# DLRM tower: embedding lookups, pairwise feature products and a three-layer MLP

A Trainium2 kernel in raw Bass, and a series of changes to it. Each change is traced through the code, then its result is given.

The kernel handles 512 samples as four tiles of 128. Seven short tables are looked up as one-hot matmuls in four phases, each table split into a high and a low F32R part, while the other nineteen tables are fetched by indirect DMA, transposed on the tensor engine and copied into `feat_T`. For each tile `gram` multiplies the features of four samples at a time, `pick` copies the wanted products from PSUM into `pairs`, and 21 further products come from `direct_pairs` on the vector engine and are placed on the spare partitions of `pairs`. Layer 1 multiplies `pairs` by `w1_pair`, whose rows the sync engine loads to the partitions of their products, and two more layers give `y_sb`. The engines run separate streams ordered by counting semaphores such as `rows_in`, `bank_full`, `bank_copied`, `onehot_used` and `gram_done`.

## The inputs

The reference program's inputs, by name, type and shape:

~~~text
r_dense_features: float32 [512, 128]
ids: int32 [512, 26]
tbl_0: float32 [125000, 128]
tbl_1: float32 [12500, 128]
tbl_2: float32 [12500, 128]
tbl_3: float32 [1250, 128]
tbl_4: float32 [1250, 128]
tbl_5: float32 [1250, 128]
tbl_6: float32 [1250, 128]
tbl_7: float32 [1250, 128]
tbl_8: float32 [1000, 128]
tbl_9: float32 [1000, 128]
tbl_10: float32 [12500, 128]
tbl_11: float32 [1250, 128]
tbl_12: float32 [12500, 128]
tbl_13: float32 [1000, 128]
tbl_14: float32 [12500, 128]
tbl_15: float32 [1000, 128]
tbl_16: float32 [1000, 128]
tbl_17: float32 [1000, 128]
tbl_18: float32 [12500, 128]
tbl_19: float32 [1000, 128]
tbl_20: float32 [12500, 128]
tbl_21: float32 [1000, 128]
tbl_22: float32 [12500, 128]
tbl_23: float32 [1250, 128]
tbl_24: float32 [1000, 128]
tbl_25: float32 [1250, 128]
W_top1: float32 [607, 512]
b_top1: float32 [512]
W_top2: float32 [512, 256]
b_top2: float32 [256]
W_top3: float32 [256, 1]
~~~

## The kernel

This version passes the check below.

~~~python
from contextlib import ExitStack
import concourse.bass as bass
from concourse import mybir
F32 = mybir.dt.float32
F32R = mybir.dt.float32r
I32 = mybir.dt.int32
ALU = mybir.AluOpType
ACT = mybir.ActivationFunctionType
P = 128
Q = 32
NSPARSE = 26
NF = NSPARSE + 1
NDIRECT = 7
NSLOT = NF - NDIRECT
GS = 4
GB = 8
HS = 2
ONEHOT = (9, 10, 14, 16, 17, 18, 20)
FETCH_RUNS = (((21, 22, 23, 24),), ((19,), (25, 26)), ((8, 11), (12, 13)), ((0, 1, 2, 3),), ((4, 5, 6, 7),),
              ((15,),))
GROUPS_AFTER_PHASE = ((0, 1), (2, 3), (4,), (5,))
GROUPS_AFTER = ((0,), (1, 2), (3,), (4,), (5,))
GROUPS_AFTER_LAST = ((), (0, 1), (2,), (3,), ())
LAST_GROUPS = (4, 5)
DIRECT_GROUP = 5
DIRECT_BETWEEN = 3
VEC_PHASE = 2
PADS = Q - NF
FETCH_GROUPS = tuple(tuple(n for run in group for n in run) for group in FETCH_RUNS)
FETCHED = tuple(n for group in FETCH_GROUPS for n in group if n > 0)
DIRECT = (0, *range(NSLOT + 1, NF))
DIRECT_PAIRS = tuple((i, j) for i in DIRECT for j in DIRECT if i < j)
def dlrm_tower(nc, dense, ids, ids_onehot, tables, w1, b1, w2, b2, w3, out):
    batch, _ = ids.shape
    nt = batch // P
    h1n = w1.shape[1]
    h2n = w2.shape[1]
    m1 = h1n // P
    m2 = h2n // P
    nc_pair = NSLOT // 4
    n_fg = len(FETCH_GROUPS)
    n_gb = P // GS // GB
    gram_rows = Q * (GS - 1) + NF
    n_direct = len(DIRECT_PAIRS)
    n_pairs = NF * (NF - 1) // 2
    direct_at = [(nc_pair - 1 - e // (4 * PADS), Q * (e // PADS % 4) + NF + e % PADS) for e in range(n_direct)]
    short = tables[ONEHOT[0] - 1].shape[0]
    n_full = short // P
    n_rest = short - n_full * P
    n_oc = n_full + 1
    nh = len(ONEHOT)
    n_phase = -(-nh // HS)
    n_products = 4
    n_stage, n_parts = 4, 2 * HS
    assert sorted(ONEHOT + FETCHED) == list(range(1, NF)) and n_rest > 0 and NSLOT % 4 == 0
    assert all(tables[n - 1].shape[0] == short for n in ONEHOT)
    assert all(n in FETCH_GROUPS[0] + FETCH_GROUPS[1] for n in DIRECT[1:]) and batch == 512
    assert n_direct == 4 * PADS + 1
    w1_loads = []
    row = P
    for c in range(nc_pair):
        w1_loads.append([c, slice(0, 3 * Q + 1, Q), row])
        row += 4
    direct_first = {(0, NSLOT + 1): row}
    row += NF - 1 - NSLOT
    for i in range(1, NSLOT + 1):
        p0 = Q * ((i - 1) % 4) + i + 1
        w1_loads.append([(i - 1) // 4, slice(p0, p0 + NF - 1 - i), row])
        row += NF - 1 - i
    direct_first[(NSLOT + 1, NSLOT + 2)] = row
    for e, pair in enumerate(DIRECT_PAIRS):
        c, p0 = direct_at[e]
        if pair in direct_first:
            row = direct_first[pair]
        if pair in direct_first or e % PADS == 0:
            w1_loads.append([c, slice(p0, p0 + 1), row])
        else:
            w1_loads[-1][1] = slice(w1_loads[-1][1].start, p0 + 1)
        row += 1
    with ExitStack() as ctx:
        def sb(name, shape, dt=F32):
            return ctx.enter_context(nc.sbuf_tensor(name, shape, dt))
        def ps(name, shape):
            return ctx.enter_context(nc.psum_tensor(name, shape, F32))
        def sem(name):
            return ctx.enter_context(nc.semaphore(name))
        idx = sb("idx", [P, nt * NSPARSE], I32)
        ident = sb("ident", [P, P])
        row_of = sb("row_of", [P, n_oc])
        ids_all = sb("ids_all", [P, 2, HS * batch], I32)
        onehot = sb("onehot", [P, n_oc, HS, batch], F32R)
        stage = sb("stage", [P, n_stage, n_oc * P])
        tbl_hi = sb("tbl_hi", [P, n_parts, n_oc * P], F32R)
        tbl_lo = sb("tbl_lo", [P, n_parts, n_oc * P], F32R)
        dense_sb = sb("dense_sb", [P, nt, P])
        rows = sb("rows", [P, 2, len(FETCHED), P])
        feat_T = sb("feat_T", [P, nt, P, Q])
        products = sb("products", [P, n_products, P])
        direct = sb("direct", [P, 2, P])
        pairs = sb("pairs", [P, 2, nc_pair, P])
        w1_pair = sb("w1_pair", [P, nc_pair, h1n])
        w1_dense = sb("w1_dense", [P, 2, h1n])
        w2_sb = sb("w2_sb", [P, m1, h2n])
        vec_rows = sb("vec_rows", [m1 + 2 * m2, P])
        vec_T = sb("vec_T", [P, m1 + 2 * m2])
        b1_sb = vec_T[:, 0:m1]
        b2_sb = vec_T[:, m1:m1 + m2]
        w3_sb = vec_T[:, m1 + m2:m1 + 2 * m2]
        h1_T = sb("h1_T", [P, m1, P])
        h2_T = sb("h2_T", [P, m2, P])
        y_sb = sb("y_sb", [P, nt])
        ps_feat = ps("ps_feat", [P, 2, 4, P])
        ps_gram = ps("ps_gram", [P, 2, GB, GS, Q])
        ps_onehot = ps_gram[:, :, :, :, :].rearrange("p v (h q) g i -> p v h (q g i)", h=HS)
        ps_h1 = ps("ps_h1", [P, m1, P])
        ps_h2 = ps("ps_h2", [P, 512])
        idx_in = sem("idx_in")
        ids_in = [sem(f"ids_in_{v}") for v in range(n_phase)]
        dense_in = sem("dense_in")
        table_in = [sem(f"table_in_{h}") for h in range(nh)]
        w1_in = sem("w1_in")
        wd_in = sem("wd_in")
        w2_in = sem("w2_in")
        vec_in = sem("vec_in")
        vec_tp = sem("vec_tp")
        vec_ready = sem("vec_ready")
        ident_zero = sem("ident_zero")
        ident_ready = sem("ident_ready")
        row_ready = sem("row_ready")
        stage_zero = sem("stage_zero")
        w1_zero = sem("w1_zero")
        pad_zero = sem("pad_zero")
        direct_zero = sem("direct_zero")
        wd_ready = sem("wd_ready")
        hi_ready = sem("hi_ready")
        lo_ready = sem("lo_ready")
        onehot_ready = sem("onehot_ready")
        onehot_used = sem("onehot_used")
        onehot_copied = sem("onehot_copied")
        rows_in = [[sem(f"rows_in_{t}_{k}") for k in range(n_fg)] for t in range(nt)]
        direct_mul = sem("direct_mul")
        direct_ready = sem("direct_ready")
        bank_full = [sem("bank0_full"), sem("bank1_full")]
        bank_copied = [sem("bank0_copied"), sem("bank1_copied")]
        gram_done = sem("gram_done")
        pairs_dve = sem("pairs_dve")
        pairs_act = sem("pairs_act")
        h1_mm = sem("h1_mm")
        h1_half = sem("h1_half")
        h1_ready = sem("h1_ready")
        h1_rest = sem("h1_rest")
        h2_mm = sem("h2_mm")
        h2_ready = sem("h2_ready")
        y_mm = sem("y_mm")
        y_ready = sem("y_ready")
        out_done = sem("out_done")
        def phase_tables(v):
            return min(HS, nh - HS * v)
        def fetched_count(k):
            return sum(n > 0 for n in FETCH_GROUPS[k])
        def rows_slot(n):
            return FETCHED.index(n)
        def row_of_sample(t, n):
            return dense_sb[:, t, :] if n == 0 else rows[:, t % 2, rows_slot(n), :]
        def bank_use(t, k):
            return len(range(k % 2, n_fg, 2)) * t + k // 2
        def copy_group(copy, t, k):
            at = 0
            for run in FETCH_RUNS[k]:
                step = run[1] - run[0] if len(run) > 1 else 1
                last = copy(feat_T[:, t, :, run[0]:run[-1] + 1:step].rearrange("d p n -> d n p"),
                            ps_feat[:, k % 2, at:at + len(run), :])
                at += len(run)
            return last
        def copy_onehot(copy, v, e):
            return copy(feat_T[:, :, :, ONEHOT[HS * v + e]],
                        ps_onehot[:, v % 2, e, :].rearrange("d (t p) -> d t p", p=P))
        def h1_at(t, m):
            if t == nt - 1 and m >= m1 // 2:
                return ps_feat[:, 0, m - m1 // 2, :]
            return ps_h1[:, m, :]
        def pick(copy, u, g, r):
            t, a = divmod(u, n_gb)
            src = ps_gram[Q * g:Q * g + NF, u % 2, :, g, r:NSLOT:4].rearrange("j q c -> j c q")
            p0 = GS * GB * a + g
            return copy(pairs[Q * r:Q * r + NF, t % 2, :, p0:p0 + GS * (GB - 1) + 1:GS], src)
        block = ctx.enter_context(nc.Block())
        @block.sync
        def _(sp):
            def load_ids(v):
                n = phase_tables(v) * batch
                sp.dma_start(ids_all[:, v % 2, 0:n], ids_onehot[:, HS * batch * v:HS * batch * v + n]
                             .to_broadcast([P, n])).then_inc(ids_in[v], 16)
            def load_w1(first, end):
                if first == 0:
                    sp.wait_ge(w1_zero, 1)
                for c, rows_at, row in w1_loads[first:end]:
                    n = len(range(rows_at.start, rows_at.stop, rows_at.step or 1))
                    sp.dma_start(w1_pair[rows_at, c, :], w1[row:row + n, :]).then_inc(w1_in, 16)
            sp.dma_start(idx[:, :], ids.rearrange("(p t) f -> p (t f)", t=nt)).then_inc(idx_in, 16)
            load_ids(0)
            sp.wait_ge(stage_zero, 1)
            for h, n in enumerate(ONEHOT):
                if h >= n_stage:
                    sp.wait_ge(lo_ready, h - n_stage + 1)
                tbl = tables[n - 1]
                sp.dma_start(stage[:, h % n_stage, 0:n_full * P],
                             tbl[0:n_full * P, :].rearrange("(p c) d -> p (c d)", p=P)).then_inc(table_in[h], 16)
                sp.dma_start(stage[0:n_rest, h % n_stage, n_full * P:],
                             tbl[n_full * P:, :]).then_inc(table_in[h], 16)
                if h == 1:
                    load_ids(1)
                    sp.dma_start(dense_sb[:, :, :], dense.rearrange("(p t) d -> p t d", t=nt)).then_inc(dense_in, 16)
                if h % HS == 1 and h // HS + 1 >= 2 and h // HS + 1 < n_phase:
                    v = h // HS + 1
                    sp.wait_ge(onehot_ready, n_oc * (v - 1))
                    load_ids(v)
                if h == n_stage + 1:
                    load_w1(0, len(w1_loads) // 2)
            sp.dma_start(vec_rows[0:m1, :], b1.rearrange("(m p) -> m p", p=P)).then_inc(vec_in, 16)
            sp.dma_start(vec_rows[m1:m1 + m2, :], b2.rearrange("(m p) -> m p", p=P)).then_inc(vec_in, 16)
            sp.dma_start(vec_rows[m1 + m2:, :], w3.rearrange("(m p) n -> m (p n)", p=P)).then_inc(vec_in, 16)
            load_w1(len(w1_loads) // 2, len(w1_loads))
            sp.dma_start(w1_dense[:, 0, :], w1[0:P, :]).then_inc(wd_in, 16)
            sp.dma_start(w1_dense[:, 1, :], w1[P + n_pairs:, :]).then_inc(wd_in, 16)
            sp.dma_start(w2_sb[:, :, :], w2.rearrange("(m p) n -> p m n", p=P)).then_inc(w2_in, 16)
            sp.wait_ge(y_ready, nt)
            sp.dma_start(out.rearrange("(p t) o -> p (t o)", t=nt), y_sb[:, :]).then_inc(out_done, 16)
            sp.wait_ge(out_done, 16)
        @block.gpsimd
        def _(pool):
            nc.gpsimd.iota(row_of[:, 0:n_full], [[1, n_full]], base=0, channel_multiplier=n_full,
                           allow_small_or_imprecise_dtypes=True).then_inc(row_ready, 1)
            nc.gpsimd.iota(row_of[:, n_full:n_oc], [[1, 1]], base=n_full * P, channel_multiplier=1,
                           allow_small_or_imprecise_dtypes=True).then_inc(row_ready, 1)
            nc.gpsimd.memset(ident[:, :], 0.0).then_inc(ident_zero, 1)
            pool.wait_ge(ident_zero, 1)
            nc.gpsimd.affine_select(out=ident[:, :], in_=ident[:, :], compare_op=ALU.not_equal, fill=1.0,
                                    base=0, pattern=[[-1, P]], channel_multiplier=1).then_inc(ident_ready, 1)
            pool.wait_ge(idx_in, 16)
            for t in range(nt):
                for k, group in enumerate(FETCH_GROUPS):
                    if t >= 2:
                        pool.wait_ge(bank_full[k % 2], bank_use(t - 2, k) + 1)
                    if t >= 2 and k == 0:
                        pool.wait_ge(direct_ready, n_direct * (t - 1))
                    for n in group:
                        if n == 0:
                            continue
                        c = t * NSPARSE + n - 1
                        pool.indirect_dma_start(
                            rows[:, t % 2, rows_slot(n), :], None, tables[n - 1][:, :],
                            bass.IndirectOffsetOnAxis(ap=idx[:, c:c + 1], axis=0),
                        ).then_inc(rows_in[t][k], 16)
        @block.tensor
        def _(pe):
            def lookup_onehot(v):
                if v >= 2:
                    pe.wait_ge(onehot_copied, v - 1)
                es = range(phase_tables(v))
                if v == 0:
                    steps = [(e, c) for e in es for c in range(n_oc)]
                else:
                    steps = [(e, c) for c in range(n_oc) for e in es]
                for part, part_ready in ((tbl_hi, hi_ready), (tbl_lo, lo_ready)):
                    for e, c in steps:
                        h = HS * v + e
                        if c == 0:
                            pe.wait_ge(part_ready, h + 1)
                        if part is tbl_hi and e == 0:
                            pe.wait_ge(onehot_ready, n_oc * v + c + 1)
                        last = nc.tensor.matmul(
                            ps_onehot[:, v % 2, e, :], part[:, h % n_parts, c * P:(c + 1) * P],
                            onehot[:, c, e, :], start=(c == 0 and part is tbl_hi),
                            stop=(c == n_oc - 1 and part is tbl_lo))
                        if part is tbl_lo and e == len(es) - 1:
                            last.then_inc(onehot_used, 1)
            def transpose_group(t, k):
                if t == 0 and 0 in FETCH_GROUPS[k]:
                    pe.wait_ge(dense_in, 16)
                pe.wait_ge(rows_in[t][k], 16 * fetched_count(k))
                if bank_use(t, k):
                    pe.wait_ge(bank_copied[k % 2], bank_use(t, k))
                for at, n in enumerate(FETCH_GROUPS[k]):
                    last = nc.tensor.transpose(ps_feat[:, k % 2, at, :], row_of_sample(t, n), ident[:, :])
                if k == DIRECT_GROUP:
                    pe.wait_ge(direct_ready, n_direct * (t + 1))
                    for e in range(2):
                        last = nc.tensor.transpose(ps_feat[:, k % 2, 2 + e, :], direct[:, e, :], ident[:, :])
                last.then_inc(bank_full[k % 2], 1)
            def gram(t):
                for k in (n_fg - 2, n_fg - 1):
                    pe.wait_ge(bank_copied[k % 2], bank_use(t, k) + 1)
                if t == 0:
                    pe.wait_ge(pad_zero, 2)
                    pe.wait_ge(onehot_copied, n_phase)
                for a in range(n_gb):
                    u = t * n_gb + a
                    if u >= 2:
                        pe.wait_ge(pairs_dve, u - 1)
                        pe.wait_ge(pairs_act, u - 1)
                    for q in range(GB):
                        p0 = GS * (a * GB + q)
                        feats = feat_T[:, t, p0:p0 + GS, :]
                        last = nc.tensor.matmul(ps_gram[0:gram_rows, u % 2, q, :, 0:NSLOT],
                                                feats.rearrange("d g n -> d (g n)")[:, 0:gram_rows],
                                                feats[:, :, 1:NSLOT + 1], start=True, stop=True)
                    last.then_inc(gram_done, 1)
            def layer_1(t):
                if t == 0:
                    pe.wait_ge(w1_in, 16 * len(w1_loads))
                    pe.wait_ge(wd_ready, 1)
                else:
                    pe.wait_ge(h1_ready, t)
                for m in range(m1):
                    nc.tensor.matmul(h1_at(t, m), w1_dense[:, 0, m * P:(m + 1) * P], feat_T[:, t, :, 0],
                                     start=(m == 0 or (t == nt - 1 and m == m1 // 2)), stop=False,
                                     skip_group_check=True)
                groups = GROUPS_AFTER_LAST if t + 1 == nt - 1 else GROUPS_AFTER
                if t + 1 < nt:
                    for k in groups[0]:
                        transpose_group(t + 1, k)
                pe.wait_ge(pairs_dve, n_gb * (t + 1))
                pe.wait_ge(pairs_act, n_gb * (t + 1))
                for m in range(m1):
                    for c in range(nc_pair):
                        last = nc.tensor.matmul(h1_at(t, m), w1_pair[:, c, m * P:(m + 1) * P],
                                                pairs[:, t % 2, c, :], start=False, stop=(c == nc_pair - 1),
                                                skip_group_check=True)
                    if m == m1 - 1:
                        last.then_inc(h1_mm, 1)
                    elif t == nt - 1 and m == m1 // 2 - 1:
                        last.then_inc(h1_half, 1)
                    if m == 0 and 1 <= t < nt - 1:
                        layer_3(t - 1)
                    if t + 1 < nt:
                        for k in groups[m + 1]:
                            transpose_group(t + 1, k)
            def layer_2(t):
                if t == 0:
                    pe.wait_ge(w2_in, 16)
                    pe.wait_ge(vec_ready, 1)
                else:
                    pe.wait_ge(y_ready, t)
                pe.wait_ge(h1_ready, t + 1)
                for m in range(m2):
                    for c in range(m1):
                        if t == nt - 1 and m == 0 and c == m1 // 2:
                            pe.wait_ge(h1_rest, 1)
                        last = nc.tensor.matmul(ps_h2[:, m * P:(m + 1) * P], w2_sb[:, c, m * P:(m + 1) * P],
                                                h1_T[:, c, :], start=(c == 0), stop=(c == m1 - 1))
                last.then_inc(h2_mm, 1)
            def layer_3(t):
                pe.wait_ge(h2_ready, t + 1)
                for c in range(m2):
                    last = nc.tensor.matmul(ps_h2[:, h2n:h2n + 1], h2_T[:, c, :], w3_sb[:, c:c + 1],
                                            start=(c == 0), stop=(c == m2 - 1))
                last.then_inc(y_mm, 1)
            pe.wait_ge(ident_ready, 1)
            for v in range(n_phase):
                lookup_onehot(v)
                if v == VEC_PHASE:
                    pe.wait_ge(vec_in, 48)
                    nc.tensor.transpose(ps_h2[:, 0:m1 + 2 * m2], vec_rows[:, :],
                                        ident[0:m1 + 2 * m2, 0:m1 + 2 * m2]).then_inc(vec_tp, 1)
                for k in GROUPS_AFTER_PHASE[v]:
                    transpose_group(0, k)
            for t in range(nt):
                gram(t)
                if 1 <= t < nt - 1:
                    layer_2(t - 1)
                layer_1(t)
                if t == nt - 2:
                    transpose_group(nt - 1, LAST_GROUPS[0])
                    layer_2(t)
                    transpose_group(nt - 1, LAST_GROUPS[1])
                    layer_3(t)
            layer_2(nt - 1)
            layer_3(nt - 1)
        @block.vector
        def _(dve):
            def make_onehot(v, c):
                if c == 0:
                    dve.wait_ge(ids_in[v], 16)
                    if v == 0:
                        dve.wait_ge(row_ready, 2)
                if v > 0:
                    dve.wait_ge(onehot_used, n_oc * (v - 1) + c + 1)
                n = phase_tables(v) * batch
                nc.vector.tensor_scalar(onehot[:, c, :, :].rearrange("p h b -> p (h b)")[:, 0:n],
                                        ids_all[:, v % 2, 0:n], row_of[:, c:c + 1], None,
                                        ALU.is_equal).then_inc(onehot_ready, 1)
            def direct_pairs(t, e0, e1):
                if e0 == 0:
                    for k in (0, 1):
                        dve.wait_ge(rows_in[t][k], 16 * fetched_count(k))
                    dve.wait_ge(dense_in, 16)
                for e in range(e0, e1):
                    i, j = DIRECT_PAIRS[e]
                    column = direct_at[e][1]
                    n = n_direct * t + e
                    if n >= n_products:
                        dve.wait_ge(direct_ready, n - n_products + 1)
                    nc.vector.tensor_tensor_reduce(
                        out=products[:, n % n_products, :], in0=row_of_sample(t, i),
                        in1=row_of_sample(t, j),
                        scale=1.0, scalar=0.0, op0=ALU.mult, op1=ALU.add,
                        accum_out=direct[:, e // (4 * PADS), column:column + 1]).then_inc(direct_ready, 1)
            def copy_bank0(t, groups):
                for k in groups:
                    if k % 2 == 0:
                        dve.wait_ge(bank_full[0], bank_use(t, k) + 1)
                        copy_group(nc.vector.tensor_copy, t, k).then_inc(bank_copied[0], 1)
            def relu_2(t):
                dve.wait_ge(h2_mm, t + 1)
                for m in range(m2):
                    last = nc.vector.tensor_scalar(h2_T[:, m, :], ps_h2[:, m * P:(m + 1) * P],
                                                   b2_sb[:, m:m + 1], 0.0, ALU.add, ALU.max)
                last.then_inc(h2_ready, 1)
            def copy_y(t):
                dve.wait_ge(y_mm, t + 1)
                nc.vector.tensor_copy(y_sb[:, t:t + 1], ps_h2[:, h2n:h2n + 1]).then_inc(y_ready, 1)
            nc.vector.memset(stage[:, :, n_full * P:], 0.0).then_inc(stage_zero, 1)
            nc.vector.memset(direct[:, :, :], 0.0).then_inc(direct_zero, 1)
            for v in range(n_phase):
                for c in range(n_oc):
                    make_onehot(v, c)
                for e in range(phase_tables(v)):
                    h = HS * v + e
                    dve.wait_ge(hi_ready, h + 1)
                    if v >= 2:
                        dve.wait_ge(onehot_used, n_oc * (v - 1))
                    nc.vector.tensor_tensor(tbl_lo[:, h % n_parts, :], stage[:, h % n_stage, :],
                                            tbl_hi[:, h % n_parts, :].bitcast(F32),
                                            ALU.subtract).then_inc(lo_ready, 1)
                if v == VEC_PHASE:
                    dve.wait_ge(vec_tp, 1)
                    nc.vector.tensor_copy(vec_T[:, :], ps_h2[:, 0:m1 + 2 * m2]).then_inc(vec_ready, 1)
            direct_pairs(0, 0, n_direct)
            dve.wait_ge(wd_in, 32)
            nc.vector.tensor_tensor(w1_dense[:, 0, :], w1_dense[:, 0, :], w1_dense[:, 1, :],
                                    ALU.add).then_inc(wd_ready, 1)
            for t in range(nt):
                for u in range(t * n_gb, (t + 1) * n_gb):
                    dve.wait_ge(gram_done, u + 1)
                    for g in range(GS // 2):
                        for r in range(4):
                            last = pick(nc.vector.tensor_copy, u, g, r)
                    last.then_inc(pairs_dve, 1)
                    if t + 1 < nt - 1:
                        e0 = DIRECT_BETWEEN * (u - t * n_gb)
                        direct_pairs(t + 1, e0, e0 + DIRECT_BETWEEN)
                if 1 <= t < nt - 1:
                    relu_2(t - 1)
                if t + 1 < nt - 1:
                    copy_bank0(t + 1, (0,))
                    if t >= 1:
                        copy_y(t - 1)
                    direct_pairs(t + 1, n_gb * DIRECT_BETWEEN, n_direct)
                    copy_bank0(t + 1, (2, 4))
                elif t + 1 == nt - 1:
                    direct_pairs(t + 1, 0, 8)
                    copy_y(t - 1)
                    copy_bank0(t + 1, (0,))
                    direct_pairs(t + 1, 8, 15)
                    copy_bank0(t + 1, (2,))
                    direct_pairs(t + 1, 15, n_direct)
                    copy_bank0(t + 1, (4,))
                if t == nt - 2:
                    relu_2(t)
                    copy_y(t)
            dve.wait_ge(h1_mm, nt)
            for m in range(m1 // 2, m1):
                last = nc.vector.tensor_scalar(h1_T[:, m, :], h1_at(nt - 1, m), b1_sb[:, m:m + 1], 0.0,
                                               ALU.add, ALU.max)
            last.then_inc(h1_rest, 1)
            relu_2(nt - 1)
            copy_y(nt - 1)
        @block.scalar
        def _(act):
            def copy_onehot_phase(v):
                act.wait_ge(onehot_used, n_oc * (v + 1))
                for e in range(phase_tables(v)):
                    last = copy_onehot(nc.scalar.copy, v, e)
                last.then_inc(onehot_copied, 1)
            def copy_banks(t, groups):
                for k in groups:
                    if k % 2 == 1 or t == 0:
                        act.wait_ge(bank_full[k % 2], bank_use(t, k) + 1)
                        if k == DIRECT_GROUP:
                            nc.scalar.copy(pairs[:, t % 2, nc_pair - 1, :], ps_feat[:, 1, 2, :])
                            nc.scalar.copy(pairs[0:Q, t % 2, nc_pair - 2, :], ps_feat[0:Q, 1, 3, :])
                        copy_group(nc.scalar.copy, t, k).then_inc(bank_copied[k % 2], 1)
            def relu_1(t):
                if t < nt - 1:
                    act.wait_ge(h1_mm, t + 1)
                else:
                    act.wait_ge(h1_half, 1)
                for m in range(m1 if t < nt - 1 else m1 // 2):
                    last = nc.scalar.activation(h1_T[:, m, :], ps_h1[:, m, :], ACT.Relu, bias=b1_sb[:, m:m + 1])
                last.then_inc(h1_ready, 1)
            act.wait_ge(direct_zero, 1)
            nc.scalar.copy(w1_pair[:, :, :].rearrange("p c n -> p (c n)"),
                           direct[:, 0, 0:1].to_broadcast([P, nc_pair * h1n])).then_inc(w1_zero, 1)
            for v in range(n_phase):
                for e in range(phase_tables(v)):
                    h = HS * v + e
                    act.wait_ge(table_in[h], 32)
                    if v >= 2:
                        act.wait_ge(onehot_used, n_oc * (v - 1))
                    nc.scalar.copy(tbl_hi[:, h % n_parts, :], stage[:, h % n_stage, :]).then_inc(hi_ready, 1)
                if v == 1:
                    nc.scalar.copy(feat_T[:, :, :, NF:Q].rearrange("d t p n -> d (t p) n"),
                                   direct[:, 0, 0:1].to_broadcast([P, nt * P * (Q - NF)])
                                   .rearrange("d (b n) -> d b n", n=Q - NF)).then_inc(pad_zero, 1)
                if v >= 1:
                    copy_onehot_phase(v - 1)
                    copy_banks(0, GROUPS_AFTER_PHASE[v - 1])
                if v == 1:
                    nc.scalar.copy(pairs[:, :, :, :].rearrange("p u c b -> p (u c b)"),
                                   direct[:, 0, 0:1].to_broadcast([P, 2 * nc_pair * P])).then_inc(pad_zero, 1)
            copy_onehot_phase(n_phase - 1)
            copy_banks(0, GROUPS_AFTER_PHASE[n_phase - 1])
            act.wait_ge(vec_ready, 1)
            for t in range(nt):
                for u in range(t * n_gb, (t + 1) * n_gb):
                    act.wait_ge(gram_done, u + 1)
                    for g in range(GS // 2, GS):
                        for r in range(4):
                            last = pick(nc.scalar.copy, u, g, r)
                    last.then_inc(pairs_act, 1)
                if t + 1 < nt - 1:
                    copy_banks(t + 1, range(n_fg))
                elif t + 1 == nt - 1:
                    copy_banks(t + 1, (k for k in range(n_fg) if k not in LAST_GROUPS))
                relu_1(t)
                if t + 1 == nt - 1:
                    copy_banks(t + 1, LAST_GROUPS)
TABLES = [f"tbl_{f}" for f in range(NSPARSE)]
INPUTS = ["r_dense_features", "ids"] + TABLES + ["W_top1", "b_top1", "W_top2", "b_top2", "W_top3"]
def kernel(**inputs):
    import numpy as np
    import concourse.bacc as bacc
    from concourse.bass_utils import run_bass_kernel_spmd
    nc = bacc.Bacc("TRN2", target_bir_lowering=False, num_devices=1)
    arrays, ap = {}, {}
    def give(name, a):
        a = np.ascontiguousarray(a)
        arrays[f"in_{name}"] = a
        ap[name] = nc.dram_tensor(f"in_{name}", a.shape, mybir.dt.from_np(a.dtype), kind="ExternalInput").ap()
    for name in INPUTS:
        give(name, inputs[name])
    ids = np.asarray(inputs["ids"])
    ids = ids.reshape(P, -1, NSPARSE)[:, :, [n - 1 for n in ONEHOT]]
    give("ids_onehot", ids.transpose(2, 1, 0).reshape(1, -1))
    out = nc.dram_tensor("out_y", (inputs["ids"].shape[0], 1), F32, kind="ExternalOutput").ap()
    dlrm_tower(nc, ap["r_dense_features"], ap["ids"], ap["ids_onehot"], [ap[n] for n in TABLES],
               ap["W_top1"], ap["b_top1"], ap["W_top2"], ap["b_top2"], ap["W_top3"], out)
    r = run_bass_kernel_spmd(nc, [arrays], core_ids=[0])
    return r.results[0]["out_y"]
~~~

## The check

Each version is built for the chip and then run in the instruction-level simulator with its race detector on. The run must end, and the outputs must be finite and agree with the reference within bounds. A version can fail by a data race (a PSUM bank conflict among them), a semaphore race, a deadlock, NaN or inf, wrong values, a read of memory that it has not written, or a refusal by the build. The simulator fills memory that was never written with NaN and refuses most reads of bytes that still belong to an earlier tile.

## Change 1, to the kernel above

~~~diff
--- before.py
+++ after.py
@@ -16,7 +16,8 @@
 GB = 8
 HS = 2
 ONEHOT = (9, 10, 14, 16, 17, 18, 20)
-FETCH_RUNS = (((21, 22, 23, 24),), ((19,), (25, 26)), ((8, 11), (12, 13)), ((0, 1, 2, 3),), ((4, 5, 6, 7),),
+POSITIONS = (*range(19), 20, 19, *range(21, NF))
+FETCH_RUNS = (((19, 21, 22, 23),), ((24, 25, 26),), ((8, 11), (12, 13)), ((0, 1, 2, 3),), ((4, 5, 6, 7),),
               ((15,),))
 GROUPS_AFTER_PHASE = ((0, 1), (2, 3), (4,), (5,))
 GROUPS_AFTER = ((0,), (1, 2), (3,), (4,), (5,))
@@ -28,8 +29,7 @@
 PADS = Q - NF
 FETCH_GROUPS = tuple(tuple(n for run in group for n in run) for group in FETCH_RUNS)
 FETCHED = tuple(n for group in FETCH_GROUPS for n in group if n > 0)
-DIRECT = (0, *range(NSLOT + 1, NF))
-DIRECT_PAIRS = tuple((i, j) for i in DIRECT for j in DIRECT if i < j)
+DIRECT_PAIRS = tuple((i, j) for i in POSITIONS[NSLOT:] for j in POSITIONS[NSLOT:] if i < j)
 def dlrm_tower(nc, dense, ids, ids_onehot, tables, w1, b1, w2, b2, w3, out):
     batch, _ = ids.shape
     nt = batch // P
@@ -54,29 +54,20 @@
     n_stage, n_parts = 4, 2 * HS
     assert sorted(ONEHOT + FETCHED) == list(range(1, NF)) and n_rest > 0 and NSLOT % 4 == 0
     assert all(tables[n - 1].shape[0] == short for n in ONEHOT)
-    assert all(n in FETCH_GROUPS[0] + FETCH_GROUPS[1] for n in DIRECT[1:]) and batch == 512
-    assert n_direct == 4 * PADS + 1
+    assert all(n in FETCH_GROUPS[0] + FETCH_GROUPS[1] for n in POSITIONS[NSLOT:]) and batch == 512
+    assert n_direct == 4 * PADS + 1 and POSITIONS[0] == 0
+    def weight_at(i, j):
+        if (i, j) in DIRECT_PAIRS:
+            return direct_at[DIRECT_PAIRS.index((i, j))]
+        slot, row = sorted((POSITIONS.index(i), POSITIONS.index(j)))
+        return slot // 4, Q * (slot % 4) + row
     w1_loads = []
-    row = P
-    for c in range(nc_pair):
-        w1_loads.append([c, slice(0, 3 * Q + 1, Q), row])
-        row += 4
-    direct_first = {(0, NSLOT + 1): row}
-    row += NF - 1 - NSLOT
-    for i in range(1, NSLOT + 1):
-        p0 = Q * ((i - 1) % 4) + i + 1
-        w1_loads.append([(i - 1) // 4, slice(p0, p0 + NF - 1 - i), row])
-        row += NF - 1 - i
-    direct_first[(NSLOT + 1, NSLOT + 2)] = row
-    for e, pair in enumerate(DIRECT_PAIRS):
-        c, p0 = direct_at[e]
-        if pair in direct_first:
-            row = direct_first[pair]
-        if pair in direct_first or e % PADS == 0:
-            w1_loads.append([c, slice(p0, p0 + 1), row])
+    for e, (i, j) in enumerate((i, j) for i in range(NF) for j in range(i + 1, NF)):
+        c, row = weight_at(i, j)
+        if w1_loads and [c, row] == [w1_loads[-1][0], w1_loads[-1][1] + w1_loads[-1][2]]:
+            w1_loads[-1][2] += 1
         else:
-            w1_loads[-1][1] = slice(w1_loads[-1][1].start, p0 + 1)
-        row += 1
+            w1_loads.append([c, row, 1, P + e])
     with ExitStack() as ctx:
         def sb(name, shape, dt=F32):
             return ctx.enter_context(nc.sbuf_tensor(name, shape, dt))
@@ -167,13 +158,15 @@
         def copy_group(copy, t, k):
             at = 0
             for run in FETCH_RUNS[k]:
-                step = run[1] - run[0] if len(run) > 1 else 1
-                last = copy(feat_T[:, t, :, run[0]:run[-1] + 1:step].rearrange("d p n -> d n p"),
+                first = POSITIONS.index(run[0])
+                step = POSITIONS.index(run[1]) - first if len(run) > 1 else 1
+                last = copy(feat_T[:, t, :, first:first + step * (len(run) - 1) + 1:step]
+                            .rearrange("d p n -> d n p"),
                             ps_feat[:, k % 2, at:at + len(run), :])
                 at += len(run)
             return last
         def copy_onehot(copy, v, e):
-            return copy(feat_T[:, :, :, ONEHOT[HS * v + e]],
+            return copy(feat_T[:, :, :, POSITIONS.index(ONEHOT[HS * v + e])],
                         ps_onehot[:, v % 2, e, :].rearrange("d (t p) -> d t p", p=P))
         def h1_at(t, m):
             if t == nt - 1 and m >= m1 // 2:
@@ -194,9 +187,8 @@
             def load_w1(first, end):
                 if first == 0:
                     sp.wait_ge(w1_zero, 1)
-                for c, rows_at, row in w1_loads[first:end]:
-                    n = len(range(rows_at.start, rows_at.stop, rows_at.step or 1))
-                    sp.dma_start(w1_pair[rows_at, c, :], w1[row:row + n, :]).then_inc(w1_in, 16)
+                for c, p0, n, row in w1_loads[first:end]:
+                    sp.dma_start(w1_pair[p0:p0 + n, c, :], w1[row:row + n, :]).then_inc(w1_in, 16)
             sp.dma_start(idx[:, :], ids.rearrange("(p t) f -> p (t f)", t=nt)).then_inc(idx_in, 16)
             load_ids(0)
             sp.wait_ge(stage_zero, 1)
@@ -282,7 +274,8 @@
                 if bank_use(t, k):
                     pe.wait_ge(bank_copied[k % 2], bank_use(t, k))
                 for at, n in enumerate(FETCH_GROUPS[k]):
-                    last = nc.tensor.transpose(ps_feat[:, k % 2, at, :], row_of_sample(t, n), ident[:, :])
+                    src = dense_sb[:, t, :] if n == 0 else rows[:, t % 2, rows_slot(n), :]
+                    last = nc.tensor.transpose(ps_feat[:, k % 2, at, :], src, ident[:, :])
                 if k == DIRECT_GROUP:
                     pe.wait_ge(direct_ready, n_direct * (t + 1))
                     for e in range(2):
@@ -304,7 +297,7 @@
                         feats = feat_T[:, t, p0:p0 + GS, :]
                         last = nc.tensor.matmul(ps_gram[0:gram_rows, u % 2, q, :, 0:NSLOT],
                                                 feats.rearrange("d g n -> d (g n)")[:, 0:gram_rows],
-                                                feats[:, :, 1:NSLOT + 1], start=True, stop=True)
+                                                feats[:, :, 0:NSLOT], start=True, stop=True)
                     last.then_inc(gram_done, 1)
             def layer_1(t):
                 if t == 0:
@@ -394,7 +387,6 @@
                 if e0 == 0:
                     for k in (0, 1):
                         dve.wait_ge(rows_in[t][k], 16 * fetched_count(k))
-                    dve.wait_ge(dense_in, 16)
                 for e in range(e0, e1):
                     i, j = DIRECT_PAIRS[e]
                     column = direct_at[e][1]
@@ -402,8 +394,7 @@
                     if n >= n_products:
                         dve.wait_ge(direct_ready, n - n_products + 1)
                     nc.vector.tensor_tensor_reduce(
-                        out=products[:, n % n_products, :], in0=row_of_sample(t, i),
-                        in1=row_of_sample(t, j),
+                        out=products[:, n % n_products, :], in0=rows[:, t % 2, rows_slot(i), :], in1=rows[:, t % 2, rows_slot(j), :],
                         scale=1.0, scalar=0.0, op0=ALU.mult, op1=ALU.add,
                         accum_out=direct[:, e // (4 * PADS), column:column + 1]).then_inc(direct_ready, 1)
             def copy_bank0(t, groups):
~~~

The change orders features by `POSITIONS`, gives gram slots to the first twenty, forms `DIRECT_PAIRS` from the other seven, and derives `w1_loads` from `weight_at`. Two things are to be checked: whether `weight_at` puts each `w1` row on the `w1_pair` partition where `pairs` holds that product, and whether `direct_pairs`, without its `dense_in` wait, reads only rows that its `rows_in` waits cover.

With `feats[:, :, 0:NSLOT]` as the moving operand, gram column s is the feature at position s. `copy_group` and `copy_onehot` write by position: run (19, 21, 22, 23) fills columns 20 to 23 with step 1, and feature 20 fills column 19. `pick` reads columns `r:NSLOT:4`, so partition 32r + j of chunk c in `pairs` holds position j times position 4c + r.

`weight_at` takes the lower position as `slot` and returns `slot // 4, Q * (slot % 4) + row`, the same spot. Pair (19, 20) has positions 20 and 19, hence chunk 4, partition 116. The 21 pairs among positions 20 to 26 go to `direct_at`, which also gives the `accum_out` column. A load grows only over consecutive partitions of one chunk while `e` counts the rows of `w1`, so each row meets its product.

`POSITIONS[NSLOT:]` is (19, 21, 22, 23, 24, 25, 26), exactly the union of `FETCH_GROUPS[0]` and `FETCH_GROUPS[1]`. The `rows_in` waits ask for 64 and 48, all seven fetches. Feature 0 is no direct feature, so `direct_pairs` reads no `dense_sb`.

Verdict: it passes the check.

Result: the version passed the check.

## Change 2, to the kernel above

~~~diff
--- before.py
+++ after.py
@@ -24,7 +24,7 @@
 LAST_GROUPS = (4, 5)
 DIRECT_GROUP = 5
 DIRECT_BETWEEN = 3
-VEC_PHASE = 2
+VEC_PHASE = 1
 PADS = Q - NF
 FETCH_GROUPS = tuple(tuple(n for run in group for n in run) for group in FETCH_RUNS)
 FETCHED = tuple(n for group in FETCH_GROUPS for n in group if n > 0)
@@ -51,7 +51,8 @@
     nh = len(ONEHOT)
     n_phase = -(-nh // HS)
     n_products = 4
-    n_stage, n_parts = 4, 2 * HS
+    n_stage, n_hi = 3, 2 * HS
+    n_ring = n_oc + 4
     assert sorted(ONEHOT + FETCHED) == list(range(1, NF)) and n_rest > 0 and NSLOT % 4 == 0
     assert all(tables[n - 1].shape[0] == short for n in ONEHOT)
     assert all(n in FETCH_GROUPS[0] + FETCH_GROUPS[1] for n in DIRECT[1:]) and batch == 512
@@ -88,10 +89,10 @@
         ident = sb("ident", [P, P])
         row_of = sb("row_of", [P, n_oc])
         ids_all = sb("ids_all", [P, 2, HS * batch], I32)
-        onehot = sb("onehot", [P, n_oc, HS, batch], F32R)
+        onehot = sb("onehot", [P, n_ring, HS, batch], F32R)
         stage = sb("stage", [P, n_stage, n_oc * P])
-        tbl_hi = sb("tbl_hi", [P, n_parts, n_oc * P], F32R)
-        tbl_lo = sb("tbl_lo", [P, n_parts, n_oc * P], F32R)
+        tbl_hi = sb("tbl_hi", [P, n_hi, n_oc * P], F32R)
+        tbl_lo = sb("tbl_lo", [P, HS, n_oc * P], F32R)
         dense_sb = sb("dense_sb", [P, nt, P])
         rows = sb("rows", [P, 2, len(FETCHED), P])
         feat_T = sb("feat_T", [P, nt, P, Q])
@@ -262,7 +263,7 @@
                     steps = [(e, c) for e in es for c in range(n_oc)]
                 else:
                     steps = [(e, c) for c in range(n_oc) for e in es]
-                for part, part_ready in ((tbl_hi, hi_ready), (tbl_lo, lo_ready)):
+                for part, n_slots, part_ready in ((tbl_hi, n_hi, hi_ready), (tbl_lo, HS, lo_ready)):
                     for e, c in steps:
                         h = HS * v + e
                         if c == 0:
@@ -270,8 +271,8 @@
                         if part is tbl_hi and e == 0:
                             pe.wait_ge(onehot_ready, n_oc * v + c + 1)
                         last = nc.tensor.matmul(
-                            ps_onehot[:, v % 2, e, :], part[:, h % n_parts, c * P:(c + 1) * P],
-                            onehot[:, c, e, :], start=(c == 0 and part is tbl_hi),
+                            ps_onehot[:, v % 2, e, :], part[:, h % n_slots, c * P:(c + 1) * P],
+                            onehot[:, (n_oc * v + c) % n_ring, e, :], start=(c == 0 and part is tbl_hi),
                             stop=(c == n_oc - 1 and part is tbl_lo))
                         if part is tbl_lo and e == len(es) - 1:
                             last.then_inc(onehot_used, 1)
@@ -384,10 +385,11 @@
                     dve.wait_ge(ids_in[v], 16)
                     if v == 0:
                         dve.wait_ge(row_ready, 2)
-                if v > 0:
-                    dve.wait_ge(onehot_used, n_oc * (v - 1) + c + 1)
+                u = n_oc * v + c
+                if u >= n_ring:
+                    dve.wait_ge(onehot_used, u - n_ring + 1)
                 n = phase_tables(v) * batch
-                nc.vector.tensor_scalar(onehot[:, c, :, :].rearrange("p h b -> p (h b)")[:, 0:n],
+                nc.vector.tensor_scalar(onehot[:, u % n_ring, :, :].rearrange("p h b -> p (h b)")[:, 0:n],
                                         ids_all[:, v % 2, 0:n], row_of[:, c:c + 1], None,
                                         ALU.is_equal).then_inc(onehot_ready, 1)
             def direct_pairs(t, e0, e1):
@@ -428,12 +430,12 @@
                 for e in range(phase_tables(v)):
                     h = HS * v + e
                     dve.wait_ge(hi_ready, h + 1)
-                    if v >= 2:
-                        dve.wait_ge(onehot_used, n_oc * (v - 1))
-                    nc.vector.tensor_tensor(tbl_lo[:, h % n_parts, :], stage[:, h % n_stage, :],
-                                            tbl_hi[:, h % n_parts, :].bitcast(F32),
+                    if v >= 1:
+                        dve.wait_ge(onehot_used, n_oc * v)
+                    nc.vector.tensor_tensor(tbl_lo[:, e, :], stage[:, h % n_stage, :],
+                                            tbl_hi[:, h % n_hi, :].bitcast(F32),
                                             ALU.subtract).then_inc(lo_ready, 1)
-                if v == VEC_PHASE:
+                if v == VEC_PHASE + 1:
                     dve.wait_ge(vec_tp, 1)
                     nc.vector.tensor_copy(vec_T[:, :], ps_h2[:, 0:m1 + 2 * m2]).then_inc(vec_ready, 1)
             direct_pairs(0, 0, n_direct)
@@ -508,7 +510,7 @@
                     act.wait_ge(table_in[h], 32)
                     if v >= 2:
                         act.wait_ge(onehot_used, n_oc * (v - 1))
-                    nc.scalar.copy(tbl_hi[:, h % n_parts, :], stage[:, h % n_stage, :]).then_inc(hi_ready, 1)
+                    nc.scalar.copy(tbl_hi[:, h % n_hi, :], stage[:, h % n_stage, :]).then_inc(hi_ready, 1)
                 if v == 1:
                     nc.scalar.copy(feat_T[:, :, :, NF:Q].rearrange("d t p n -> d (t p) n"),
                                    direct[:, 0, 0:1].to_broadcast([P, nt * P * (Q - NF)])
~~~

The change makes `onehot` a ring of `n_oc + 4` chunks, cuts `stage` to three slots and `tbl_lo` to `HS`, and moves the `vec_rows` transpose one phase earlier. Two things are to be checked: whether the `onehot_used` waits hold every `onehot` and `tbl_lo` overwrite until its last matmul read, and whether `vec_in` can reach 48 while the tensor engine waits for it after phase 1.

Chunk u of `onehot` lies in slot u % n_ring, whose previous holder is chunk u - n_ring. `make_onehot` waits for `u - n_ring + 1` on `onehot_used`. The tensor engine raises it once per chunk, on the low-part matmul with `e == len(es) - 1`, that chunk's last read. The Trainium skill, in "TensorE: Matmul & The Clock Gate", has matmuls complete in program order, so the count covers chunks 0 to u - n_ring. `tbl_lo` slot e is rewritten after `dve.wait_ge(onehot_used, n_oc * v)`, when phases 0 to v - 1 are read. Those phases use only chunks and residuals that the vector engine issued earlier, so neither wait blocks itself.

To reach the `vec_rows` loads, the sync engine needs `w1_zero`, raised by the scalar engine's first copy; `onehot_ready` at 2 * n_oc, for `load_ids(3)`; and `lo_ready` at 6 - 3 + 1 = 4, for table 6, whose `stage` slot the subtraction of table 3 has then finished reading. `lookup_onehot(1)` itself waits for `lo_ready` 4 and for `onehot_ready` up to 2 * n_oc. Both counts therefore stand when the tensor engine meets `pe.wait_ge(vec_in, 48)`, and three loads of 16 satisfy it.

Verdict: it passes the check.

Result: the version passed the check.

## Change 3, on top of change 1

~~~diff
--- before.py
+++ after.py
@@ -151,22 +151,18 @@
             return sum(n > 0 for n in FETCH_GROUPS[k])
         def rows_slot(n):
             return FETCHED.index(n)
-        def row_of_sample(t, n):
-            return dense_sb[:, t, :] if n == 0 else rows[:, t % 2, rows_slot(n), :]
         def bank_use(t, k):
             return len(range(k % 2, n_fg, 2)) * t + k // 2
         def copy_group(copy, t, k):
             at = 0
             for run in FETCH_RUNS[k]:
-                first = POSITIONS.index(run[0])
-                step = POSITIONS.index(run[1]) - first if len(run) > 1 else 1
-                last = copy(feat_T[:, t, :, first:first + step * (len(run) - 1) + 1:step]
-                            .rearrange("d p n -> d n p"),
+                step = run[1] - run[0] if len(run) > 1 else 1
+                last = copy(feat_T[:, t, :, run[0]:run[-1] + 1:step].rearrange("d p n -> d n p"),
                             ps_feat[:, k % 2, at:at + len(run), :])
                 at += len(run)
             return last
         def copy_onehot(copy, v, e):
-            return copy(feat_T[:, :, :, POSITIONS.index(ONEHOT[HS * v + e])],
+            return copy(feat_T[:, :, :, ONEHOT[HS * v + e]],
                         ps_onehot[:, v % 2, e, :].rearrange("d (t p) -> d t p", p=P))
         def h1_at(t, m):
             if t == nt - 1 and m >= m1 // 2:
~~~

The change makes `copy_group` and `copy_onehot` index `feat_T` by feature number instead of through `POSITIONS`, and deletes `row_of_sample`. Two things are to be checked: whether every run in `FETCH_RUNS` yields a `feat_T` slice with as many columns as its `ps_feat` source, and whether each feature's column in `feat_T` is the one that `weight_at` assumes.

The runs are (19, 21, 22, 23), (24, 25, 26), (8, 11), (12, 13), (0, 1, 2, 3), (4, 5, 6, 7) and (15,). With `step = run[1] - run[0] if len(run) > 1 else 1`, all but the first are evenly spaced and give as many columns as members. The first has step 2, and 19:24:2 names 19, 21 and 23: 3 × 128 = 384 elements per partition, while `ps_feat[:, k % 2, at:at + len(run), :]` supplies 4 × 128 = 512.

The vector block is built before the scalar block. Its first `copy_group` call is `copy_bank0(t + 1, (0,))` at t = 0, for group 0, which holds this run, so the build stops at that `tensor_copy`.

At the second place there is another fault. `copy_onehot` now writes feature 20 to column 20, whereas `weight_at` still uses `POSITIONS.index`, which puts feature 20 at 19 and feature 19 at 20. That would give wrong products, but only in a kernel that runs; the size check comes first. Deleting `row_of_sample` is harmless, since the version it starts from reads `rows` and `dense_sb` directly.

Verdict: the build refuses it.

Result: the version was refused by the build.

~~~text
AssertionError: tensor_copy free size mismatch: AP[0] has 384 elements per partition, AP[1] has 512 elements per partition
  line 369, in dlrm_tower: @block.vector
  line 443, in _: copy_bank0(t + 1, (0,))
  line 400, in copy_bank0: copy_group(nc.vector.tensor_copy, t, k).then_inc(bank_copied[0], 1)
  line 160, in copy_group: last = copy(feat_T[:, t, :, run[0]:run[-1] + 1:step].rearrange("d p n -> d n p"),
~~~

## Change 4, on top of change 2

~~~diff
--- before.py
+++ after.py
@@ -216,11 +216,11 @@
                     v = h // HS + 1
                     sp.wait_ge(onehot_ready, n_oc * (v - 1))
                     load_ids(v)
-                if h == n_stage + 1:
+                if h == n_stage:
+                    sp.dma_start(vec_rows[0:m1, :], b1.rearrange("(m p) -> m p", p=P)).then_inc(vec_in, 16)
+                    sp.dma_start(vec_rows[m1:m1 + m2, :], b2.rearrange("(m p) -> m p", p=P)).then_inc(vec_in, 16)
+                    sp.dma_start(vec_rows[m1 + m2:, :], w3.rearrange("(m p) n -> m (p n)", p=P)).then_inc(vec_in, 16)
                     load_w1(0, len(w1_loads) // 2)
-            sp.dma_start(vec_rows[0:m1, :], b1.rearrange("(m p) -> m p", p=P)).then_inc(vec_in, 16)
-            sp.dma_start(vec_rows[m1:m1 + m2, :], b2.rearrange("(m p) -> m p", p=P)).then_inc(vec_in, 16)
-            sp.dma_start(vec_rows[m1 + m2:, :], w3.rearrange("(m p) n -> m (p n)", p=P)).then_inc(vec_in, 16)
             load_w1(len(w1_loads) // 2, len(w1_loads))
             sp.dma_start(w1_dense[:, 0, :], w1[0:P, :]).then_inc(wd_in, 16)
             sp.dma_start(w1_dense[:, 1, :], w1[P + n_pairs:, :]).then_inc(wd_in, 16)
@@ -422,7 +422,7 @@
             def copy_y(t):
                 dve.wait_ge(y_mm, t + 1)
                 nc.vector.tensor_copy(y_sb[:, t:t + 1], ps_h2[:, h2n:h2n + 1]).then_inc(y_ready, 1)
-            nc.vector.memset(stage[:, :, n_full * P:], 0.0).then_inc(stage_zero, 1)
+            nc.vector.memset(stage[:, :, n_full * P:].bitcast(F32), 0.0).then_inc(stage_zero, 1)
             nc.vector.memset(direct[:, :, :], 0.0).then_inc(direct_zero, 1)
             for v in range(n_phase):
                 for c in range(n_oc):
~~~

The change issues the `vec_rows` loads and the first half of the `w1_pair` loads at `h == n_stage`, and adds `.bitcast(F32)` to the memset of `stage`. Two things are to be checked: whether `w1_zero` can be raised without anything the sync engine issues after `load_w1` waits for it, and whether the memset still zeroes the same `stage` columns before `stage_zero`.

At h = 3 the sync engine issues three `vec_rows` loads and then calls `load_w1(0, len(w1_loads) // 2)`, which starts with `sp.wait_ge(w1_zero, 1)`. The scalar engine raises `w1_zero` with its first copy, behind `direct_zero`, and `direct_zero` comes from the vector engine's second memset, which stands before any wait of that engine. Nothing in this chain needs tables 4 to 6 or `load_ids(3)`, so the wait ends. The waits already passed at h = 3, `lo_ready` 1 and `onehot_ready` n_oc, need only tables and ids loaded before. The totals stay 3 × 16 = 48 on `vec_in` and 16 per entry of `w1_loads` on `w1_in`, as the second half still follows the loop and the same `w1_zero` wait.

`stage` is declared without a dtype, and `sb` defaults to F32, so `.bitcast(F32)` names the same elements: the last P columns of all three slots on 128 partitions. The memset raises `stage_zero` once, and `sp.wait_ge(stage_zero, 1)` precedes table 0. Each load of the last chunk writes only `0:n_rest`, so the rows from `n_rest` up stay zero through every reuse.

Verdict: it passes the check.

Result: the version passed the check.

## Change 5, to the kernel above

~~~diff
--- before.py
+++ after.py
@@ -304,7 +304,7 @@
                         feats = feat_T[:, t, p0:p0 + GS, :]
                         last = nc.tensor.matmul(ps_gram[0:gram_rows, u % 2, q, :, 0:NSLOT],
                                                 feats.rearrange("d g n -> d (g n)")[:, 0:gram_rows],
-                                                feats[:, :, 1:NSLOT + 1], start=True, stop=True)
+                                                feats[:, :, 0:NSLOT], start=True, stop=True)
                     last.then_inc(gram_done, 1)
             def layer_1(t):
                 if t == 0:
~~~

The change makes the moving operand of the matmul in `gram` take features 0 to `NSLOT - 1` of `feat_T` instead of 1 to `NSLOT`. Two things are to be checked: whether the waits in `gram` cover the copy of feature 0 into `feat_T`, and whether each product that `pick` places in `pairs` meets its own weight from `w1_loads` in `w1_pair`.

Feature 0 belongs to `FETCH_GROUPS[3]`, an odd group, with `bank_use(t, 3)` = 3t + 1, so its copy raises `bank_copied[1]` to 3t + 2. `gram` waits for `bank_use(t, k) + 1` with k = 4 and 5, which is 3t + 3 on each bank. The scalar engine copies groups 1, 3 and 5 in that order, so column 0 of `feat_T` is written in time. The first place holds.

`pick` reads gram columns `r:NSLOT:4` and writes column 4c + r to partitions 32r + j of chunk c. `w1_loads` puts the weights of features i and j, for i from 1 to `NSLOT` and j either 0 or above i, at chunk `(i - 1) // 4`, partition `Q * ((i - 1) % 4)` + j, which takes column i - 1 to be feature i. With `feats[:, :, 0:NSLOT]` column i - 1 is feature i - 1.

So partition 0 of chunk 0 holds feature 0 times itself and meets the weight of pair (0, 1), and partition 2 holds pair (0, 2) and meets the weight of (1, 2). Feature 20 has no column, so its products with features 21 to 26 appear nowhere. Layer 1 sums finite but mismatched products, and the outputs are wrong.

Verdict: it gives wrong values.

Result: the version gave wrong values.

~~~text
output 0 (512, 1): relative error 3.644e+00 (under 2e-2 is asked for); farthest at (365, 0): -1.705491542816162 for 0.4688573181629181
~~~
